# A change to a kernel

A Trainium2 kernel in Tile for eight cores. Each change is traced through the code before it is run; then its result is given, and at the end why.

## The inputs

From the reference program:

~~~python
kernel_name = 'mk_adaln_ffn_d1_seqx_r2_a36507'
~~~

The reference program's inputs, by name, type and shape, before any split over the cores:

~~~text
x: bfloat16 [4, 1024, 1024]
fside_BxSxS_0: bfloat16 [4, 1024, 1024]
cond_512: bfloat16 [4, 256]
L0_cond_w: bfloat16 [1024]
L0_cond_u: bfloat16 [1024]
L0_ffn_weight: bfloat16 [1024, 1024]
L0_ffn_bias: bfloat16 [1024]
~~~

## The kernel

This version passes the check below.

~~~python
from concourse import mybir, bass
from concourse.libnrt import PhysicalAddress, logical_to_physical_core_id, get_dma_mask_from_physical
from concourse.masks import make_identity
AF = mybir.ActivationFunctionType
OP = mybir.AluOpType
AX = mybir.AxisListType
ET = mybir.EngineType
BF = mybir.dt.bfloat16
F32 = mybir.dt.float32
CORES = ("core_a", "core_b", "hbm")
NB = 4
ORDER = """
Ta0 c1 cpe kca0 cw cs Tb0 c2 eka0 ce va0 kcb0 vb0 c3 ekb0 T1
wsg id0a0 v1 sl0 id0b0 sd0a0 wred kc1 X0 ekva0 c4 euk0 id10 ekvb0 wd X1
wpe0 sd0b0 c5 ek1 in00 wpe1 cu sd10 c7 xb02 ekm1 c6 wcp1 cde0 sn00 wcp0
eukve0 wbc in10 lne0 sn10 cdo0 rqe0 eukvo0 id01 lno0 euk1 id11 ekv1 rqo0 sd01 cne0
tabS cno0 sd11 xb10 in01 sig0 nmo0 in11 X2 xb00 nme0 sig1 a2a0 X3 sig2 sn01
xb01 T2 sig3 g10 eukvo1 g00 cde1 v2 cdo1 kc2 xb13 f0a0 tabE sn11 eukve1 aek2
f0b0 xb11 ek2 f1a0 o00 id02 lne1 snd00 sd02 f1b0 lno1 rqe1 o10 cne1 ekv2 rqo1
nme1 cno1 nmo1 sl2 T3 snd10 a2a1 id12 euk2 in02 eukve2 in12 sd12 v3 kc3 cde2
aek3 g01 cdo2 sn02 ek3 g11 f0a1 sn12 id03 lne2 id13 eukvo2 f0b1 lno2 rqe2 cne2
sd03 ekv3 rqo2 o01 cno2 nme2 sl3 snd01 f1a1 nmo2 f1b1 a2a2 euk3 sd13 in03 eukve3
o11 in13 snd11 cde3 sn03 cdo3 lne3 g02 sn13 lno3 g12 f0a2 rqo3 rqe3 cne3 eukvo3
nme3 f0b2 xb12 cno3 o02 snd02 nmo3 f1a2 a2a3 f1b2 xb03 o12 g03 snd12 g13 f0a3
f0b3 o0x3 o0y3 f1a3 snd0x3 snd0y3 f1b3 o1x3 o1y3 snd1x3 snd1y3
""".split()
GATE = 'VGGV'
WCOPY = 'S'
EKV_POOL = '123'
EUK = 'dass'
INJ_DVE = '23'
C4 = 'G'
WRED = 'S'
WSG = 'V'
E30 = 10686474581524.463
def input_shard_spec():
    return {
        "x": (None, CORES, None),
        "fside_BxSxS_0": (None, None, CORES),
        "L0_cond_w": (CORES,),
        "L0_cond_u": (CORES,),
        "L0_ffn_weight": (CORES, None),
    }
def kernel(tc, ins, outs):
    nc = tc.nc
    V, S, G, T, SP = nc.vector, nc.scalar, nc.gpsimd, nc.tensor, nc.sync
    x, kv, cond = ins["x"], ins["fside_BxSxS_0"], ins["cond_512"]
    w, u = ins["L0_cond_w"], ins["L0_cond_u"]
    wt, bias = ins["L0_ffn_weight"], ins["L0_ffn_bias"]
    out = outs[0]
    groups = [list(range(8))]
    with (
        tc.sbuf_pool(name="const", bufs=1) as cp,
        tc.sbuf_pool(name="work", bufs=2) as wp,
        tc.psum_pool(name="ptr", bufs=2) as ptr,
        tc.psum_pool(name="pu", bufs=2) as pu,
        tc.psum_pool(name="pf", bufs=2) as pf,
        tc.psum_pool(name="po", bufs=2) as po,
    ):
        wall = cp.tile([128, 8, 1024], BF, name="wall")
        arecv = [cp.tile([128, 8, 128], BF, name=f"arecv{b}") for b in range(NB)]
        pieces = [
            [(i * n, n) for i in range(1024 // n)] for n in (512, 512, 512, 256)
        ]
        orecv = [
            [cp.tile([128, 7, n], BF, name=f"orecv{b}_{lo}") for lo, n in pieces[b]] for b in range(NB)
        ]
        kload0 = [cp.tile([128, 4, 128], BF, name=f"kload0{h}") for h in range(2)]
        kload = [None] + [cp.tile([128, 8, 128], BF, name=f"kload{b}") for b in range(1, NB)]
        xrow = [cp.tile([128, 1024], BF, name=f"xrow{b}") for b in range(NB)]
        wsb = cp.tile([128, 1024], BF, name="wsb")
        condr = cp.tile([NB, 256], BF, name="condr")
        wu = cp.tile([128, 2], BF, name="wu")
        biasb = cp.tile([128, 1024], BF, name="biasb")
        def load_k0(h):
            SP.dma_start(out=kload0[h][:], in_=kv[0, h * 512 : (h + 1) * 512].rearrange("(p j) c -> p j c", j=4))
        def load_k(b):
            SP.dma_start(out=kload[b][:], in_=kv[b].rearrange("(p j) c -> p j c", j=8))
        with tc.manual_schedule(engines={ET.SP}):
            load_k0(0)
            SP.dma_start(out=condr[:], in_=cond[:, :])
            load_k0(1)
            SP.dma_start(out=wu[:, 0:1], in_=w[:].rearrange("(c o) -> c o", o=1))
            SP.dma_start(out=wu[:, 1:2], in_=u[:].rearrange("(c o) -> c o", o=1))
            load_k(1)
            SP.dma_start(out=wsb[:], in_=wt[:, :])
            for b in range(NB):
                SP.dma_start(out=xrow[b][:], in_=x[b])
            SP.dma_start(out=biasb[:], in_=bias[:].rearrange("(o f) -> o f", o=1).broadcast_to([128, 1024]))
            load_k(2)
            load_k(3)
        pid = SP.partition_id()
        ident = cp.tile([128, 128], BF, name="ident")
        make_identity(nc, ident[:])
        def small(name, n=NB, p=128):
            return cp.tile([p, n], F32, name=name)
        ones, sums, sdiag = small("ones", 128, NB), small("sums", 1, NB), small("sdiag", NB, NB)
        tf, dec, dec2, fac, lnfac, cap, lnf, lna = (small(n) for n in ("tf", "dec", "dec2", "fac", "lnfac", "cap", "lnf", "lna"))
        half1, slackb, uf, eu, kcap, ew, e1, tiny, thirty, lnhalf, asum, al2 = (
            small(n, 1) for n in ("half1", "slackb", "uf", "eu", "kcap", "ew", "e1", "tiny", "thirty", "lnhalf", "asum", "al2")
        )
        diag = [cp.tile([128, 128], BF, name=f"diag{b}") for b in range(NB)]
        sgn = cp.tile([128, 1024], BF, name="sgn")
        wdiag = cp.tile([128, 128], BF, name="wdiag")
        wmine = cp.tile([128, 1024], BF, name="wmine")
        sig = [cp.tile([128, 8, 128], BF, name=f"sig{b}") for b in range(NB)]
        dummy = cp.tile([128, 512], BF, name="dummy")
        xb = [[cp.tile([128, 512], F32, name=f"xb{b}{h}") for h in range(2)] for b in range(NB)]
        aek = {}
        for b in map(int, INJ_DVE):
            aek[b] = [cp.tile([128, 513], BF, name=f"aek{b}{e}") for e in range(2)]
            G.memset(aek[b][0][:, 512:513], 0.0)
            G.memset(aek[b][1][:, 0:1], 0.0)
        st = [dict() for _ in range(NB)]
        g = {}
        ops = {}
        with (
            tc.collective(
                replica_groups=groups,
                shared_outs=[wall[:]] + [t[:] for t in arecv] + [t[:] for ts in orecv for t in ts],
                sems=1 + NB + sum(len(p) for p in pieces),
            ) as cc,
            tc.manual_schedule(engines={ET.Activation, ET.PE, ET.DVE, ET.Pool, ET.SP}),
        ):
            sw, sa, so = cc.sems[0], cc.sems[1 : 1 + NB], cc.sems[1 + NB :]
            def warm(n):
                ps = po.tile([128, 512], F32, name="pout")
                for _ in range(n):
                    T.matmul(ps[:], dummy[:, 0:128], dummy[:], start=True, stop=True)
            def c1():
                V.tensor_reduce(sums[:], condr[:], AX.X, OP.add)
                V.tensor_scalar(sdiag[:], ident[0:NB, 0:NB], sums[:, 0:1], None, OP.mult)
            def cpe():
                g["pc"] = pu.tile([128, NB], F32, name="pc", tag="u")
                T.matmul(g["pc"][:], ones[:], sdiag[:], start=True, stop=True)
            def cw():
                S.activation(ew[:], wu[:, 0:1], AF.Exp)
                S.activation(e1[:], ew[:], AF.Exp, scale=-1.0, bias=lnhalf[:, 0:1])
            def c2():
                V.tensor_scalar(tf[:], g["pc"][:], -1.0, 80.0, OP.mult, OP.min)
            def ce():
                S.activation(tf[:], tf[:], AF.Exp)
            def c3():
                V.tensor_scalar(tf[:], tf[:], 1.0, None, OP.add)
                V.reciprocal(tf[:], tf[:])
                V.tensor_scalar(dec[:], tf[:], 1.0, e1[:, 0:1], OP.add, OP.mult)
                V.tensor_scalar(diag[0][:], ident[:], dec[:, 0:1], None, OP.mult)
                V.tensor_tensor(dec2[:], dec[:], dec[:], OP.mult)
            def cs():
                V.tensor_copy(uf[:], wu[:, 1:2])
                V.tensor_scalar(slackb[:], uf[:], -1.0, 30.0, OP.mult, OP.add)
                V.tensor_scalar(kcap[:], slackb[:], 30.0, 88.0, OP.max, OP.min)
            def cu():
                S.activation(eu[:], uf[:], AF.Exp)
            def c4():
                eng = G if C4 == "G" else V
                eng.tensor_scalar(fac[:], tf[:], 0.2, 0.8, OP.mult, OP.add)
                eng.tensor_scalar(cap[:], fac[:], 1e8, None, OP.mult)
                for b in range(1, NB):
                    eng.tensor_scalar(diag[b][:], ident[:], dec[:, b : b + 1], None, OP.mult)
            def c7():
                S.activation(lnf[:], tf[:], AF.Ln, scale=0.5, bias=half1[:, 0:1])
            def c6():
                V.tensor_scalar(lna[:], lnf[:], ew[:, 0:1], None, OP.subtract)
            def c5():
                S.activation(lnfac[:], fac[:], AF.Ln)
            def wred():
                if WRED == "S":
                    S.activation(wmine[:], wsb[:], AF.Abs, accum_out=asum[:, 0:1])
                else:
                    V.tensor_reduce(asum[:], wsb[:], AX.X, OP.add, apply_absolute_value=True)
            def wsg():
                (G if WSG == "G" else V).tensor_scalar(sgn[:], wsb[:], 0.0, 0.5, OP.is_ge, OP.subtract)
            def wd():
                V.tensor_scalar(al2[:], asum[:], 2.0 / 1024.0, None, OP.mult)
                V.tensor_scalar(wdiag[:], ident[:], al2[:, 0:1], None, OP.mult)
            def wpe(h):
                g[h] = po.tile([128, 512], F32, name="pout")
                for i in range(4):
                    cb = h * 4 + i
                    T.matmul(g[h][:, i * 128 : (i + 1) * 128], sgn[:, cb * 128 : (cb + 1) * 128], wdiag[:], start=True, stop=True)
            def wcp(h):
                cols = slice(h * 512, (h + 1) * 512)
                if WCOPY == "S":
                    S.activation(wmine[:, cols], g[h][:], AF.Copy)
                else:
                    V.tensor_copy(wmine[:, cols], g[h][:])
            def wbc():
                inc = cc.remote_dma_broadcast_einops(wall[:], wmine[:], remote_sem=sw, repeat="R p f -> S p R f")
                cc.wait_inc(sw, inc, acquire=[wall[:]])
            def sig_t(b):
                pt = ptr.tile([128, 8, 128], BF, name="pt")
                for j in range(8):
                    T.transpose(pt[:, j, :], xrow[b][:, j * 128 : (j + 1) * 128], ident[:])
                st[b]["sigt"] = pt
            def sigmoid(b):
                S.activation(sig[b][:], st[b]["sigt"][:], AF.Sigmoid)
            def interleave(t):
                return t.rearrange("c e (p j) -> c e j p", j=2)
            def t0(h):
                pt = st[0][f"pt{h}"] = ptr.tile([128, 2, 2, 128], BF, name="pt")
                for j in range(4):
                    T.transpose(pt[:, j % 2, j // 2, :], kload0[h][:, j, :], ident[:])
            def kc0(h):
                kc = st[0][f"kc{h}"] = cp.tile([128, 2, 256], BF, name=f"kc0{h}")
                V.tensor_scalar(interleave(kc[:]), st[0][f"pt{h}"][:], 30.0, None, OP.min)
            def v0(h):
                if h == 0:
                    st[0]["v"] = wp.tile([128, 2, 512], BF, name="v", bufs=3)
                S.activation(interleave(st[0]["v"][:, :, 256 * h : 256 * h + 256]), st[0][f"pt{h}"][:], AF.Copy)
            def ek0(h):
                ek = st[0][f"ek{h}"] = cp.tile([128, 2, 256], BF, name=f"ek0{h}")
                S.activation(ek[:], st[0][f"kc{h}"][:], AF.Exp)
            def ekv0(h):
                if h == 0:
                    st[0]["ekv"] = wp.tile([128, 2, 512], BF, name="ekv")
                cols = slice(256 * h, 256 * h + 256)
                V.tensor_tensor(st[0]["ekv"][:, :, cols], st[0][f"ek{h}"][:], st[0]["v"][:, :, cols], OP.mult)
            def id00(h):
                ea, eb = st[0]["ek0"], st[0].get("ek1")
                up = st[0][f"ud0{h}"] = pu.tile([128, 512], F32, name="up", tag="u")
                cur = ea if h == 0 else eb
                T.matmul(up[:, 0:256], ident[:], cur[:, 0, :], start=True, stop=False)
                if h == 1:
                    T.matmul(up[:, 0:1], diag[0][:], ea[:, 1, 255:256], start=False, stop=False)
                T.matmul(up[:, 1:256], diag[0][:], cur[:, 1, 0:255], start=False, stop=True)
            def sd00(h):
                a2 = dec2[:, 0:1].broadcast_to([128, 256])
                if h == 0:
                    st[0]["rd0"] = wp.tile([128, 512], BF, name="rd0")
                res = st[0]["rd0"]
                cols = slice(256 * h, 256 * h + 256)
                V.tensor_tensor_scan(
                    res[:, cols], a2, st[0][f"ud0{h}"][:, 0:256], 0.0 if h == 0 else res[:, 255:256], OP.mult, OP.add
                )
            def id10():
                ea, eb = st[0]["ek0"], st[0]["ek1"]
                up = st[0]["ud1"] = pu.tile([128, 512], F32, name="up", tag="u")
                T.matmul(up[:, 0:256], ident[:], ea[:, 1, :], start=True, stop=False)
                T.matmul(up[:, 256:512], ident[:], eb[:, 1, :], start=False, stop=False)
                T.matmul(up[:, 0:255], diag[0][:], ea[:, 0, 1:256], start=False, stop=False)
                T.matmul(up[:, 255:511], diag[0][:], eb[:, 0, :], start=False, stop=True)
            def front_t(b):
                pt = ptr.tile([128, 2, 4, 128], BF, name="pt")
                for j in range(8):
                    T.transpose(pt[:, j % 2, j // 2, :], kload[b][:, j, :], ident[:])
                st[b]["pt"] = pt
            def front_v(b):
                v = wp.tile([128, 2, 512], BF, name="v", bufs=3)
                S.activation(v[:].rearrange("c e (p j) -> c e j p", j=4), st[b]["pt"][:], AF.Copy)
                st[b]["v"] = v
            def front_kc(b):
                st[b]["kc"] = wp.tile([128, 2, 512], BF, name="kc")
                V.tensor_scalar(st[b]["kc"][:], st[b]["v"][:], kcap[:, 0:1] if EUK[b] == "a" else 30.0, None, OP.min)
            def front_ek(b):
                st[b]["ek"] = st[b]["E"] = wp.tile([128, 2, 512], BF, name="E")
                S.activation(st[b]["ek"][:], st[b]["kc"][:], AF.Exp)
            def front_ekm(b):
                st[b]["ek"] = wp.tile([128, 2, 512], BF, name="ekm", bufs=1)
                V.tensor_scalar(st[b]["ek"][:], st[b]["E"][:], E30, None, OP.min)
            def front_aek(b):
                S.activation(aek[b][0][:, 0:512], st[b]["kc"][:, 0, :], AF.Exp, bias=lna[:, b : b + 1])
                S.activation(aek[b][1][:, 1:513], st[b]["kc"][:, 1, :], AF.Exp, bias=lna[:, b : b + 1])
            def front_ekv(b):
                st[b]["ekv"] = wp.tile([128, 2, 512], BF, name="ekv")
                eng = G if str(b) in EKV_POOL else V
                eng.tensor_tensor(st[b]["ekv"][:], st[b]["ek"][:], st[b]["v"][:], OP.mult)
            def front_sl(b):
                st[b]["sl"] = wp.tile([128, 2, 512], F32, name="slack", bufs=1)
                if EUK[b] == "d":
                    V.tensor_scalar(st[b]["sl"][:], st[b]["v"][:], uf[:, 0:1], 30.0, OP.add, OP.min)
                else:
                    S.activation(st[b]["sl"][:], st[b]["v"][:], AF.Relu, scale=-1.0, bias=slackb[:, 0:1])
            def front_euk(b):
                st[b]["euk"] = wp.tile([128, 2, 512], BF, name="euk")
                if EUK[b] == "a":
                    V.tensor_scalar(st[b]["euk"][:], st[b]["E"][:], eu[:, 0:1], E30, OP.mult, OP.min)
                elif EUK[b] == "d":
                    S.activation(st[b]["euk"][:], st[b]["sl"][:], AF.Exp)
                else:
                    S.activation(st[b]["euk"][:], st[b]["sl"][:], AF.Exp, scale=-1.0, bias=thirty[:, 0:1])
            def front_eukv(b, e):
                st[b][f"eukv{e}"] = wp.tile([128, 512], BF, name=f"eukv{e}")
                G.tensor_tensor(st[b][f"eukv{e}"][:], st[b]["euk"][:, e, :], st[b]["v"][:, e, :], OP.mult)
            SRC = {"d": "ek", "n": "ekv"}
            def inject(b, nm, back):
                if b == 0 and nm == "d":
                    return id10()
                d, src = diag[b][:], st[b][SRC[nm]]
                if nm == "d" and b in aek:
                    up = st[b][f"u{nm}{back}"] = wp.tile([128, 512], BF, name=f"ub{back}")
                    if back:
                        V.tensor_tensor(up[:], src[:, 1, :], aek[b][0][:, 1:513], OP.add)
                    else:
                        V.tensor_tensor(up[:], src[:, 0, :], aek[b][1][:, 0:512], OP.add)
                    return
                up = pu.tile([128, 512], F32, name="up", tag="u")
                if not back:
                    T.matmul(up[:], ident[:], src[:, 0, :], start=True, stop=False)
                    T.matmul(up[:, 1:512], d, src[:, 1, 0:511], start=False, stop=True)
                else:
                    T.matmul(up[:], ident[:], src[:, 1, :], start=True, stop=False)
                    T.matmul(up[:, 0:511], d, src[:, 0, 1:512], start=False, stop=True)
                st[b][f"u{nm}{back}"] = up
            def scan(b, nm, back):
                a2 = dec2[:, b : b + 1].broadcast_to([128, 512])
                up = st[b][f"u{nm}{back}"]
                res = wp.tile([128, 512], BF, name=f"r{nm}{back}")
                if not back:
                    V.tensor_tensor_scan(res[:], a2, up[:], 0.0, OP.mult, OP.add)
                else:
                    V.tensor_tensor_scan(res[:, ::-1], a2, up[:, ::-1], 0.0, OP.mult, OP.add)
                st[b][f"r{nm}{back}"] = res
            def combine(b, nm, e):
                d = diag[b][:]
                ctr = st[b]["euk"][:, e, :] if nm == "d" else st[b][f"eukv{e}"][:]
                fe, bo = st[b][f"r{nm}0"], st[b][f"r{nm}1"]
                ps = pf.tile([128, 512], F32, name="ps", tag="f")
                T.matmul(ps[:], ident[:], ctr, start=True, stop=False)
                T.matmul(ps[:], d if e else ident[:], fe[:], start=False, stop=False)
                T.matmul(ps[:], ident[:] if e else d, bo[:], start=False, stop=True)
                st[b][f"c{nm}{e}"] = ps
            def ln(b, e):
                st[b][f"ln{e}"] = wp.tile([128, 512], F32, name=f"ln{e}", bufs=1)
                S.activation(st[b][f"ln{e}"][:], st[b][f"cd{e}"][:], AF.Ln, bias=tiny[:, 0:1])
            def rq(b, e):
                st[b][f"rq{e}"] = wp.tile([128, 512], BF, name=f"rq{e}")
                S.activation(st[b][f"rq{e}"][:], st[b][f"ln{e}"][:], AF.Exp, scale=-1.0, bias=lnfac[:, b : b + 1])
            def num(b, e):
                if "at" not in st[b]:
                    st[b]["at"] = wp.tile([128, 8, 128], BF, name="at")
                atv = st[b]["at"][:].rearrange("c s q -> c (s q)").rearrange("c (m e) -> c e m", e=2)
                V.scalar_tensor_tensor(atv[:, e, :], st[b][f"rq{e}"][:], cap[:, b : b + 1], st[b][f"cn{e}"][:], OP.min, OP.mult)
            def a2a(b):
                inc = cc.remote_dma_broadcast_einops(arecv[b][:], st[b]["at"][:], remote_sem=sa[b], rearrange="R p S q -> S p R q")
                cc.wait_inc(sa[b], inc, acquire=[arecv[b][:]])
            def xbias(b, h):
                cols = slice(h * 512, (h + 1) * 512)
                G.tensor_tensor(xb[b][h][:], xrow[b][:, cols], biasb[:, cols], OP.add)
            def gate(b, h):
                st[b][f"am{h}"] = wp.tile([128, 4, 128], BF, name=f"am{h}")
                blk = slice(4 * h, 4 * h + 4)
                eng = V if GATE[b] == "V" else G
                eng.tensor_tensor(st[b][f"am{h}"][:], arecv[b][:, blk, :], sig[b][:, blk, :], OP.mult)
            def ffn(b, h, part):
                if part == 0:
                    st[b][f"po{h}"] = po.tile([128, 512], F32, name="pout")
                for r in range(4 * part, 4 * part + 4):
                    T.matmul(
                        st[b][f"po{h}"][:],
                        st[b][f"am{part}"][:, r % 4, :],
                        wall[:, 4 * h : 4 * h + 4, r * 128 : (r + 1) * 128],
                        start=r == 0,
                        stop=r == 7,
                    )
            def ffn_out(b, i):
                lo, n = pieces[b][i]
                h, c = lo // 512, lo % 512
                ob = st[b][f"ob{i}"] = wp.tile([128, n], BF, name=f"ob{i}_{n}", bufs=n // 256)
                V.tensor_tensor(ob[:], st[b][f"po{h}"][:, c : c + n], xb[b][h][:, c : c + n], OP.add)
            def send(b, i):
                lo, n = pieces[b][i]
                sem, ob, dst_t = so[sum(len(p) for p in pieces[:b]) + i], st[b][f"ob{i}"], orecv[b][i]
                for arm in tc.SwitchCoreId([ET.Pool], n=128):
                    rank = arm.logical % 8
                    base = arm.logical - rank
                    node = arm.node_id_4
                    if rank == 0:
                        inc = 0
                        for k in range(1, 8):
                            src = logical_to_physical_core_id(base + k, node)
                            inc += bin(get_dma_mask_from_physical(src, arm.pa.phys)).count("1")
                        cc.wait_entry_barrier(synchronizes=[])
                        cc.wait_inc(sem, inc, acquire=[dst_t[:]])
                    else:
                        dst = PhysicalAddress.from_phys(logical_to_physical_core_id(base, node), node_id=node)
                        cc.remote_dma(
                            dst_t[:, rank - 1, :],
                            ob[:],
                            remote_sem=sem,
                            pid=dst.pnc,
                            routing_id=dst.rid,
                            dma_engine_mask=get_dma_mask_from_physical(arm.pa.phys, dst.phys),
                        )
                ov = out[b].rearrange("(r q) o -> q r o", q=128)[:, :, lo : lo + n]
                with tc.If(pid == 0):
                    SP.dma_start(out=ov[:, 0, :], in_=ob[:])
                    SP.dma_start(out=ov[:, 1:8, :], in_=dst_t[:])
            for f in (c1, cpe, cw, c2, ce, c3, cs, cu, c4, c5, c6, c7, wred, wsg, wd, wbc):
                ops[f.__name__] = f
            ops["tabS"] = lambda: S.preload_act_table_set("sigmoid_and_others")
            ops["tabE"] = lambda: S.preload_act_table_set("natural_log_exp_and_others")
            def add(name, f, *args):
                ops[name] = lambda: f(*args)
            for h in range(2):
                add(f"wpe{h}", wpe, h)
                add(f"wcp{h}", wcp, h)
                for nm, f in (("T", t0), ("kc", kc0), ("v", v0), ("ek", ek0), ("ekv", ekv0), ("id0", id00), ("sd0", sd00)):
                    add(f"{nm}{'ab'[h]}0", f, h)
            for b in range(NB):
                for nm, f in (
                    ("T", front_t), ("v", front_v), ("kc", front_kc), ("ek", front_ek), ("ekv", front_ekv),
                    ("ekm", front_ekm), ("aek", front_aek), ("sl", front_sl), ("euk", front_euk), ("X", sig_t), ("sig", sigmoid), ("a2a", a2a),
                ):
                    add(f"{nm}{b}", f, b)
                for h in range(2):
                    e = "eo"[h]
                    for nm in "dn":
                        add(f"i{nm}{h}{b}", inject, b, nm, h)
                        add(f"s{nm}{h}{b}", scan, b, nm, h)
                        add(f"c{nm}{e}{b}", combine, b, nm, h)
                    for nm, f in (("eukv", front_eukv), ("ln", ln), ("rq", rq), ("nm", num)):
                        add(f"{nm}{e}{b}", f, b, h)
                    for nm, f in (("g", gate), ("xb", xbias)):
                        add(f"{nm}{h}{b}", f, b, h)
                    names = (f"{h}",) if b < 3 else (f"{h}x", f"{h}y")
                    for q, nm in enumerate(names):
                        add(f"o{nm}{b}", ffn_out, b, len(names) * h + q)
                        add(f"snd{nm}{b}", send, b, len(names) * h + q)
                    add(f"f{h}a{b}", ffn, b, h, 0)
                    add(f"f{h}b{b}", ffn, b, h, 1)
            S.preload_act_table_set("natural_log_exp_and_others")
            V.memset(dummy[:], 0.0)
            V.memset(lnhalf[:], -0.6931471805599453)
            V.memset(tiny[:], 1e-19)
            V.memset(half1[:], 0.5)
            V.memset(thirty[:], 30.0)
            V.memset(ones[:], 1.0)
            warm(7)
            for name in ORDER:
                ops[name]()
~~~

## The check

Each version is built for the chip and then run in the instruction-level simulator with its race detector on. The run must end, and the outputs must be finite and agree with the reference within bounds. A version can fail by a data race, a semaphore race, a deadlock, NaN or inf, wrong values, a read of memory that it has not written, or a refusal by the build. The simulator fills memory that was never written with NaN and refuses most reads of bytes that still belong to an earlier tile. Tile gives a tile its slot at its first write; tiles of one tag take their slots in the order in which the code first writes them, while other ready work may be reordered; a deadlock over slots is found when the kernel is built.

## Change 1, to the kernel above

~~~diff
--- before.py
+++ after.py
@@ -118,11 +118,12 @@
             tc.collective(
                 replica_groups=groups,
                 shared_outs=[wall[:]] + [t[:] for t in arecv] + [t[:] for ts in orecv for t in ts],
-                sems=1 + NB + sum(len(p) for p in pieces),
+                sems=1 + NB + sum(len(p) for p in pieces) + 3,
             ) as cc,
             tc.manual_schedule(engines={ET.Activation, ET.PE, ET.DVE, ET.Pool, ET.SP}),
         ):
-            sw, sa, so = cc.sems[0], cc.sems[1 : 1 + NB], cc.sems[1 + NB :]
+            sw, sa, so, loc = cc.sems[0], cc.sems[1 : 1 + NB], cc.sems[1 + NB : -3], cc.sems[-3:]
+            sent = []
             def warm(n):
                 ps = po.tile([128, 512], F32, name="pout")
                 for _ in range(n):
@@ -360,6 +361,7 @@
                 V.tensor_tensor(ob[:], st[b][f"po{h}"][:, c : c + n], xb[b][h][:, c : c + n], OP.add)
             def send(b, i):
                 lo, n = pieces[b][i]
+                k = len(sent)
                 sem, ob, dst_t = so[sum(len(p) for p in pieces[:b]) + i], st[b][f"ob{i}"], orecv[b][i]
                 for arm in tc.SwitchCoreId([ET.Pool], n=128):
                     rank = arm.logical % 8
@@ -367,25 +369,42 @@
                     node = arm.node_id_4
                     if rank == 0:
                         inc = 0
-                        for k in range(1, 8):
-                            src = logical_to_physical_core_id(base + k, node)
+                        for r in range(1, 8):
+                            src = logical_to_physical_core_id(base + r, node)
                             inc += bin(get_dma_mask_from_physical(src, arm.pa.phys)).count("1")
                         cc.wait_entry_barrier(synchronizes=[])
                         cc.wait_inc(sem, inc, acquire=[dst_t[:]])
                     else:
                         dst = PhysicalAddress.from_phys(logical_to_physical_core_id(base, node), node_id=node)
+                        mask = get_dma_mask_from_physical(arm.pa.phys, dst.phys)
+                        if k >= 3:
+                            settle(k - 3, mask)
                         cc.remote_dma(
                             dst_t[:, rank - 1, :],
                             ob[:],
                             remote_sem=sem,
                             pid=dst.pnc,
                             routing_id=dst.rid,
-                            dma_engine_mask=get_dma_mask_from_physical(arm.pa.phys, dst.phys),
+                            dma_engine_mask=mask,
+                            local_sem=loc[k % 3],
                         )
+                sent.append(ob)
                 ov = out[b].rearrange("(r q) o -> q r o", q=128)[:, :, lo : lo + n]
                 with tc.If(pid == 0):
                     SP.dma_start(out=ov[:, 0, :], in_=ob[:])
                     SP.dma_start(out=ov[:, 1:8, :], in_=dst_t[:])
+            def settle(k, mask):
+                cc.wait_inc(loc[k % 3], bin(mask).count("1"), acquire_for_writing=[sent[k][:]], block_collective=True)
+            def settle_all():
+                for arm in tc.SwitchCoreId([ET.Pool], n=128):
+                    rank = arm.logical % 8
+                    if rank:
+                        dst = PhysicalAddress.from_phys(
+                            logical_to_physical_core_id(arm.logical - rank, arm.node_id_4), node_id=arm.node_id_4
+                        )
+                        mask = get_dma_mask_from_physical(arm.pa.phys, dst.phys)
+                        for k in range(len(sent) - 3, len(sent)):
+                            settle(k, mask)
             for f in (c1, cpe, cw, c2, ce, c3, cs, cu, c4, c5, c6, c7, wred, wsg, wd, wbc):
                 ops[f.__name__] = f
             ops["tabS"] = lambda: S.preload_act_table_set("sigmoid_and_others")
@@ -429,3 +448,4 @@
             warm(7)
             for name in ORDER:
                 ops[name]()
+            settle_all()
~~~

### Trace

1. The hunks, in order.
   - `sems=... + 3`: three more collective semaphores.
   - `sw, sa, so, loc = ...`: `so` now ends at `-3`, and `loc` takes the last three. `sent = []` is a Python list.
   - `send`: `k = len(sent)`. The inner loop variable `k` becomes `r`, and `mask` is named once. For `k >= 3`, `settle(k - 3, mask)` precedes the DMA. The DMA gains `local_sem=loc[k % 3]`, and `sent.append(ob)` follows the arms.
   - `settle`: a Pool wait on `loc[k % 3]` with `acquire_for_writing=[sent[k][:]]` and `block_collective=True`.
   - `settle_all`: a second switch over core ids that settles the last three sends. It is called once after the `ORDER` loop.
   - No pool, tag, shape or PSUM bank changes.

2. Semaphore slices. `pieces` has lengths 2, 2, 2 and 4, so 10 in all. The old total is 1 + 4 + 10 = 15 and the new one is 18. `sw` is index 0, `sa` is 1..4, `so` is `[5:-3]` = 5..14 (10 entries), and `loc` is 15..17. The `so` index is `sum(...) + i`, with last value 6 + 3 = 9, which is in range. No semaphore is shared between `so` and `loc`. The overview page of the Trainium skill gives 256 semaphores per core, of which some are reserved; 18 is a small part of that.

3. Send numbering. `ORDER` issues snd00, snd10, snd01, snd11, snd02, snd12, snd0x3, snd0y3, snd1x3, snd1y3. These are k = 0..9, because `sent.append(ob)` runs once per call, outside the arm loop. Does `k` change between arms? The rank 0 loop is now `for r in range(1, 8)`, so arm 0 does not overwrite `k`. With the old name, arm 0 would have left `k` at 7 for the later arms; the rename avoids that.

4. Name binding. `settle` is defined after `send` in the same function body, but `send` calls it only when `ops[name]()` runs, so the closure is bound by then. `settle(k - 3, mask)` takes its own `k`. At k = 3 it reads `sent[0]`, which exists since the list has 3 entries. At k = 9 it reads `sent[6]`. `settle_all` runs `range(7, 10)`, that is `sent[7]`, `sent[8]` and `sent[9]`. All ten sends are settled exactly once: 0..6 inside `send`, 7..9 at the end.

5. Values on `loc`. `loc[0]` carries k = 0, 3, 6, 9; `loc[1]` carries 1, 4, 7; `loc[2]` carries 2, 5, 8. Can two DMAs be in flight on one of these? On a sender, send 3 is issued from the Pool arm after `settle(0)` in the same arm, and likewise 6 after 3 and 9 after 6. The DMA page of the Trainium skill warns that two DMAs sharing a semaphore can fill each other's count. Here each use waits for the full count of the previous one before the next is issued, so that warning is met. In `settle_all`, k = 7, 8, 9 use `loc[1]`, `loc[2]`, `loc[0]`, one outstanding DMA each.

6. The amount waited for is `bin(mask).count("1")`. `mask` is computed from the sender's `arm.pa.phys` and `dst.phys`, and the same expression is repeated in `settle_all`. The receiver's old count sums the popcount of the mask from each source, so a remote DMA raises its remote semaphore once per engine in the mask. Does the local semaphore rise by the same number? The printed lines do not contain `remote_dma`. The skill page says each participating engine's last descriptor posts a +1, which fits the popcount, but its counts to 16 concern ordinary DMAs. This is left open and not counted as a fault.

7. Repeated `wait_inc` on one semaphore. Earlier code waits once per semaphore per core, while `loc[0]` is waited on four times by a sender. Whether the helper keeps a running target or subtracts lies outside the printed lines. The parameter is an increment, not an absolute target, and each wait passes one send's worth. The same call is also traced in many alternative arms, where per-arm accounting is needed. That helper code is left out, so the point stays an uncertainty.

8. Slot reuse of `ob`. Tags `ob0_512` and `ob1_512` have 512 // 256 = 2 slots and serve b = 0, 1, 2. The four `ob{i}_256` tags have one slot and one tile each.
   - `o02` writes the third tile of `ob0_512`, in the slot of `sent[0]`. `settle(0)` is in snd11, which `ORDER` places before `o02`.
   - `o12` reuses the slot of `sent[1]`. `settle(1)` is in snd02, before `o12`.
   - `sent[2]` to `sent[9]` are never overwritten by a later tile.

   So every `acquire_for_writing` names a tile that still holds its slot, and each reuse follows the wait for local completion.

9. Could `o02` and Pool wait on each other? DVE at `o02` needs the release of `sent[0]`, hence Pool through snd11. Pool at snd11 needs `o11`, which DVE issues before `o02`, and `settle(0)`, which needs only send 0's DMA. For `o12`, Pool must pass snd02, which needs `o02`; DVE has already issued it. No cycle.

10. SP's part. `acquire_for_writing` on `sent[0]` may also order Pool's snd11 after SP's `in_=ob[:]` read of snd00. SP's block for snd00 waits on Pool's snd00 arm, on `o00` and on the receive on core 0; all precede snd11. SP never waits on snd11 to finish snd00. On core 0 the settle arms are empty, `loc` is neither raised nor waited on, and the next writer of `ob` stays behind SP's read.

11. Cross-core waits. Core 0's `cc.wait_inc(sem, inc, acquire=[dst_t[:]])` for send k needs seven peers. A peer delays send k until its own send k - 3 has completed locally. Send k - 3 writes `orecv`, a distinct tile per piece, so it needs no consumption by core 0. The delay therefore ends, and core 0's wait still sees the full count. Pool's other work on a sender behind the settles (gates, `eukv`, `xb`, `a2a3`) is merely later.

12. `settle_all` sits at the indentation of the `for name in ORDER` loop, inside the collective's `with`, so its waits fall before that context closes. It takes the same root (`arm.logical - rank`) and node as `send`. No local increment remains unconsumed at the end. The data sent, the engines in the mask and the output DMAs are unchanged, so no value changes.

13. Weighing. Indices, bindings, slot lifetimes and wait order all close. The riskiest new access is the third tile of `ob0_512` over `sent[0]`; it closes with `settle(k - 3, mask)` at snd11, ahead of `o02`. What remains is the unseen accounting of `local_sem` and of repeated `wait_inc`; if either differs from the popcount, a hang or a semaphore race would come first. The printed lines show no fault, so the forecast is a pass.

Verdict before the run: it passes the check (chance of passing: 69 in 100).

### Result

The version failed with a semaphore race.

~~~text
concourse.bass_interp.WorkerRaceCondition: Worker process crashed during simulation: 5 (exit code 1), 6 (exit code 1), 7 (exit code 1), 8 (exit code 1)
Worker 5 raised bass_rust.SemaphoreRace: DVE (I-8416) waits for semaphore $117 collective_16_88 >= 16, which can be met by Pool (I-697) (incremented it to 8), Pool (I-1411) (incremented it to 16) and also by Pool (I-697) (incremented it to 8), Pool (I-4333) (incremented it to 24): on hardware the wait may pass after either.
(The other workers' errors are in this exception's `raised`, and on stderr.)
~~~

## Trying a fix

Worker 5's DVE instruction I-8416 wants 16 on `collective_16_88`: `loc[1]` if names count from 0, `loc[0]` if from 1. Either way I-697 supplies 8, then I-1411 or I-4333 the rest. Likely core 5's mask has 8 engines and another arm's 16. `settle(k - 3, mask)` announces unequal totals, so the join pads core 5 by 8, and DVE's next write of that `ob` slot (`o12` or `o02`) waits for 16. But send k, issued in that same arm before the pad, raises the same semaphore by 8 through `local_sem=loc[k % 3]`. Its completion and the pad are unordered, so either can fill the count. The repair tried here keeps later increments off a padded count. One semaphore per send does so for all ten; equal masks would alter the sends.

~~~diff
--- before.py
+++ after.py
@@ -119,9 +119,9 @@
                 replica_groups=groups,
                 shared_outs=[wall[:]] + [t[:] for t in arecv] + [t[:] for ts in orecv for t in ts],
-                sems=1 + NB + sum(len(p) for p in pieces) + 3,
+                sems=1 + NB + 2 * sum(len(p) for p in pieces),
             ) as cc,
             tc.manual_schedule(engines={ET.Activation, ET.PE, ET.DVE, ET.Pool, ET.SP}),
         ):
-            sw, sa, so, loc = cc.sems[0], cc.sems[1 : 1 + NB], cc.sems[1 + NB : -3], cc.sems[-3:]
+            sw, sa, so, loc = cc.sems[0], cc.sems[1 : 1 + NB], cc.sems[1 + NB : 11 + NB], cc.sems[11 + NB :]
             sent = []
             def warm(n):
@@ -387,5 +387,5 @@
                             routing_id=dst.rid,
                             dma_engine_mask=mask,
-                            local_sem=loc[k % 3],
+                            local_sem=loc[k],
                         )
                 sent.append(ob)
@@ -395,5 +395,5 @@
                     SP.dma_start(out=ov[:, 1:8, :], in_=dst_t[:])
             def settle(k, mask):
-                cc.wait_inc(loc[k % 3], bin(mask).count("1"), acquire_for_writing=[sent[k][:]], block_collective=True)
+                cc.wait_inc(loc[k], bin(mask).count("1"), acquire_for_writing=[sent[k][:]], block_collective=True)
             def settle_all():
                 for arm in tc.SwitchCoreId([ET.Pool], n=128):
~~~

Each local semaphore now gets one DMA's increments and the pad of one join, and a wait after the join counts both, so no uncounted increment remains. The ten `so` entries are 5 to 14 and `loc` is 15 to 24. The new risk is 25 collective semaphores instead of 18, should an unseen limit bind. A second race behind the first is possible, but sends, settles and slot order stay as traced, which favours a pass. Chance of passing: 80 in 100.

The patched version passed the check.

The pass bears out that reuse of a `loc` slot set off the race; the message shows 8 from one send and a wait for 16, and the rule below accounts for the pad. Which arm's mask has 16 engines is not printed, and nothing was run on a chip. The failing workers are 5 to 8, which suggests a count from 1, so the try's "core 5" is probably the core of rank 4. The patch cures the reported race but gives up the three-slot rotation and takes seven more semaphores. "Each local semaphore now gets one DMA's increments and the pad" is too wide: core 0 issues no send, and an arm with the largest count gets no pad. Settling in its own switch before the send's is untested.

## Why change 1 failed

The deciding rule is a settled fact about the tools: arms may announce different totals on one slot, and a dependent after the join waits for the largest, the join padding the other arms up to it. Before the change no arm raised a `loc` semaphore, and each `so` slot served a single send.

On a chip only the checker objects: Pool issues the later send only after the earlier one's full 8, and the pad follows too, so either route to 16 includes that completion.

The trace in hindsight. Step 8 closed the reuse with "each reuse follows the wait for local completion". It asked whether DVE waits, not for which value or which increments can supply it. Step 5 checked only Pool, "each use waits for the full count of the previous one", and not the second waiter, DVE, which nothing orders before the next send's increment.

Step 7 named "per-arm accounting" and left it as an uncertainty. The code shows the need for it: `bin(mask).count("1")` is computed per arm, the `rank == 0` arm announces nothing on `loc`, and `o02` and `o12` stand after the join. A `loc[k % 3]` raised again in the arm that settles it is visible before the run; the mask widths themselves are not printed.

Step 10's "`loc` is neither raised nor waited on" on core 0 is false, since the join pads that arm. Step 13's "wait order all close" is false for the same reason as step 8: `settle(k - 3, mask)` alone does not close the third tile of `ob1_512`, because DVE's own wait is for the padded total. The indices in steps 2 to 4 recount correctly.

To carry over. When a per-arm count guards a buffer that another engine rewrites after the join, work out the padded total that engine waits for, and check whether a later send on the same semaphore slot can help to reach it.
